# A change to a kernel

A Trainium2 kernel in Tile for eight cores. Each change is traced through the code before it is run; then its result is given, and at the end why.

## The inputs

From the reference program:

~~~python
kernel_name = 'mk_adj_preln_d2_adj_r2_c40eba'
_drawn_inputs = setup_float32
def setup_float32(seed: int=0):
    np.random.seed(seed)
    _w = jnp.asarray
    def _rec_inputs():
        import jax
        import jax.numpy as jnp
        _gk = jax.random.key(0)
        x = -0.0002037 + 1 * jax.random.normal(jax.random.fold_in(_gk, 1), (5000, 128), jnp.float32)
        _a = jax.random.bernoulli(jax.random.fold_in(_gk, 2), 0.0032, (5000, 5000))
        _af = _a.astype(jnp.float32)
        adj = _af
        return (x, adj)
    x, adj = _rec_inputs()
    def _L0_gnn_setup():
        import jax, jax.numpy as jnp
        import numpy as np
        N = 5000
        F = 128
        C = 16
        AL = 0.1
        EPS = 1e-12
        key = jax.random.key(0)
        k1, k2, k3, k4 = jax.random.split(key, 4)
        A = (jax.random.uniform(k1, (N, N)) > 0.99).astype(jnp.float32)
        x = jax.random.normal(k2, (N, F), dtype=jnp.float32)
        h0 = jax.random.normal(k3, (N, F), dtype=jnp.float32)
        labels = jax.random.randint(k4, (N,), 0, C)
        y = jax.nn.one_hot(labels, C, dtype=jnp.float32)
        return {'input': x, 'A': A, 'h0': h0, 'y': y}
    _L0_gnn_all = _L0_gnn_setup()
    _L0_gnn_in = {k: v for k, v in _L0_gnn_all.items() if k in ('h0', 'y')}
    del _L0_gnn_all
    def _L1_gnn_setup():
        import jax, jax.numpy as jnp
        import numpy as np
        N = 4096
        D = 128
        ALPHA = 0.2
        NEG_INF = -9000000000000000.0
        key = jax.random.key(0)
        k1, k2, k3, k4, k5, k6 = jax.random.split(key, 6)
        inputs = jax.random.normal(k1, (N, D), dtype=jnp.float32)
        adj = (jax.random.uniform(k2, (N, N)) < 32.0 / N).astype(jnp.float32)
        adj = jnp.maximum(adj, jnp.eye(N, dtype=jnp.float32))
        cmt_weight = jax.random.uniform(k3, (N, 1), dtype=jnp.float32)
        W = jax.random.normal(k4, (D, D), dtype=jnp.float32) * (1.0 / np.sqrt(D))
        a1 = jax.random.normal(k5, (D, 1), dtype=jnp.float32) * 0.1
        a2 = jax.random.normal(k6, (D, 1), dtype=jnp.float32) * 0.1
        return {'inputs': inputs, 'adj': adj, 'cmt_weight': cmt_weight, 'W': W, 'a1': a1, 'a2': a2}
    _L1_gnn_all = _L1_gnn_setup()
    _L1_gnn_in = {k: v for k, v in _L1_gnn_all.items() if k in ('cmt_weight', 'W', 'a1', 'a2')}
    del _L1_gnn_all
    return {'x': x, 'adj': adj, 'L0_gnn_h0': _L0_gnn_in['h0'], 'L0_gnn_y': _L0_gnn_in['y'], 'L1_gnn_cmt_weight': _L1_gnn_in['cmt_weight'], 'L1_gnn_W': _L1_gnn_in['W'], 'L1_gnn_a1': _L1_gnn_in['a1'], 'L1_gnn_a2': _L1_gnn_in['a2']}
def setup_float32(seed=0):
    import zlib
    import numpy as np
    out = dict(_drawn_inputs(seed))
    spreads = {}
    factors = {'L1_gnn_a1': 3.676}
    for name, (base, spread) in spreads.items():
        noise = np.random.default_rng([zlib.crc32(name.encode()), seed]).standard_normal(out[name].shape)
        drawn = base * np.exp(spread * noise) if base else spread * noise
        out[name] = jnp.asarray(drawn.astype(out[name].dtype))
    for name, factor in factors.items():
        out[name] = (out[name] * factor).astype(out[name].dtype)
    return out
def setup_inputs():
    return {k: jnp.asarray(v).astype(jnp.bfloat16) for k, v in setup_float32(0).items()}
~~~

## The kernel

This version passes the check below.

~~~python
import math
from contextlib import ExitStack
import concourse.bass as bass
from concourse import mybir
from concourse.libnrt import PhysicalAddress
from concourse.masks import make_identity
from concourse.replica_groups import get_dma_mask_from_physical, logical_to_physical_core_id
AF = mybir.ActivationFunctionType
ALU = mybir.AluOpType
AX = mybir.AxisListType
BF = mybir.dt.bfloat16
F32 = mybir.dt.float32
U16 = mybir.dt.uint16
ET = mybir.EngineType
N, D, C = 5000, 128, 16
NT, NB, P = 40, 5, 128
NR = 8
OWN = NB * P
LAST = N - OWN
JL = NT - NB
DUP = NT * P - N
PW = 136
HW_ = PW // 2
F0 = 40.0
RMAX = math.exp(0.8 * F0)
FSAFE = 39.0
EPS = 1e-5
TINY = 1e-30
RW = 64
E1 = 3
def input_shard_spec():
    return {}
def kernel(tc, ins, outs):
    nc = tc.nc
    V, S, G, T = nc.vector, nc.scalar, nc.gpsimd, nc.tensor
    x, adj, h0, y = ins["x"], ins["adj"], ins["L0_gnn_h0"], ins["L0_gnn_y"]
    W, a1, a2 = ins["L1_gnn_W"], ins["L1_gnn_a1"], ins["L1_gnn_a2"]
    out = outs[0]
    pid = nc.partition_id()
    base = nc.s_assert_within(pid * OWN - (pid // 7) * DUP, 0, LAST,
                              skip_runtime_bounds_check_because="4480 - 120 is the largest value, at pid 7")
    def rows(t):
        return t[bass.ds(base, OWN), :].rearrange("(b p) f -> p b f", p=P)
    with (
        tc.sbuf_pool(name="cst", bufs=1) as cst,
        tc.sbuf_pool(name="big", bufs=1) as big,
        tc.sbuf_pool(name="sml", bufs=2) as sml,
        tc.tile_pool(name="drm", bufs=1, space=bass.MemoryType.DRAM) as drm,
        ExitStack() as late,
        ExitStack() as early,
    ):
        xs = big.tile([P, NB, D], BF, name="xs")
        hown = cst.tile([P, NB, D], BF, name="hown")
        at = big.tile([P, NB, NT, P], BF, name="at")
        ph1 = early.enter_context(tc.sbuf_pool(name="ph1", bufs=1))
        h = ph1.tile([P, NT, D], BF, name="h")
        yt = cst.tile([P, NT, 32], BF, name="yt")
        wn = cst.tile([P, D], BF, name="wn")
        av = cst.tile([P, 2], BF, name="av")
        h0s = cst.tile([P, NB, D], BF, name="h0s")
        V.memset(yt[:], 0.0)
        mk = big.tile([P, NT, NB, P], BF, name="mk")
        an = mk[:].rearrange("p t b i -> p (t b i)")[:, NT * OWN - N:NT * OWN]
        with tc.manual_schedule(engines={ET.SP}):
            nc.sync.dma_start(out=xs[:], in_=rows(x))
            nc.sync.dma_start(out=yt[:, 0:JL, 0:C], in_=y[0:LAST + DUP, :].rearrange("(t p) c -> p t c", p=P))
            nc.sync.dma_start(out=yt[:, JL:NT, 0:C], in_=y[LAST:N, :].rearrange("(t p) c -> p t c", p=P))
            for lo, hi in ((0, 2048), (2048, N)):
                nc.sync.dma_start(out=an[:, lo:hi], in_=adj[bass.ds(base, P), lo:hi])
        G.dma_start(out=wn[:], in_=W[:, :])
        G.dma_start(out=av[:, 0:1], in_=a2[:, :])
        G.dma_start(out=av[:, 1:2], in_=a1[:, :])
        S.preload_act_table_set("natural_log_exp_and_others")
        def load_at(b):
            for lo, hi, c in ((0, JL, 0), (JL, NT, LAST)):
                nc.sync.dma_start_transpose(out=at[:, b, lo:hi, :], in_=adj[bass.ds(base + b * P, P), c:c + (hi - lo) * P])
        ident = cst.tile([P, P], BF, name="ident")
        tn = cst.tile([P, P], BF, name="tn")
        V.memset(tn[:], TINY * N / P)
        wide = cst.tile([P, 4 * P], BF, name="wide")
        V.memset(wide[:], 1.0)
        onesb = wide[:, 0:P]
        epst = cst.tile([P, 1], F32, name="epst")
        V.memset(epst[:], EPS)
        lnc = cst.tile([P, 2], F32, name="lnc")
        V.memset(lnc[:, 0:1], math.log(0.8))
        V.memset(lnc[:, 1:2], math.log(0.2))
        negone = cst.tile([P, 1], F32, name="negone")
        V.memset(negone[:], -1.0)
        val = cst.tile([P, NT], BF, name="val")
        V.memset(val[:], 1.0)
        V.memset(val[0:DUP, JL:JL + 1], 0.0)
        vdup = cst.tile([P, RW], BF, name="vdup")
        V.memset(vdup[:], 1.0)
        V.memset(vdup[0:DUP, :], 0.0)
        vown = cst.tile([P, NB], F32, name="vown")
        V.tensor_copy(out=vown[:], in_=val[:, bass.ds(pid * NB, NB)])
        y4 = cst.tile([P, 10, P], BF, name="y4")
        own4 = cst.tile([P, NB, P], BF, name="own4")
        wcat = cst.tile([P, D + 2], BF, name="wcat")
        xh = cst.tile([P, NB, D], F32, name="xh")
        x1 = cst.tile([P, NB, D], F32, name="x1")
        x1p = cst.tile([P, NB, D], F32, name="x1p")
        x1d = drm.tile([NB * P, D], F32, name="x1d")
        payf = [cst.tile([P, n, HW_], F32, name=f"payf{k}") for k, n in enumerate((E1, NB - E1))]
        every = [big.tile([P, NR, n, HW_], F32, name=f"every{k}") for k, n in enumerate((E1, NB - E1))]
        for t in payf:
            V.memset(t[:], 0.0)
        rrow = cst.tile([P, NB, P], BF, name="rrow")
        safe = cst.tile([1, 1], mybir.dt.int32, name="safe")
        free = at[:].rearrange("p b t i -> p (b t i)")
        gath = [free[:, 0:3072].rearrange("p (r b f) -> p r b f", r=NR, f=D),
                free[:, 3072:5120].rearrange("p (r b f) -> p r b f", r=NR, f=D)]
        gv = free[:, 5120:11520].rearrange("p (k n) -> p k n", n=NB * P)
        xwv = free[:, 11520:19200].rearrange("p (k n) -> p k n", n=NB * P)
        rlv = free[:, 19200:25600].rearrange("p (k n) -> p k n", n=NB * P)
        with tc.psum_pool(name="psA", bufs=1) as psA, tc.psum_pool(name="psS", bufs=1) as psS:
            def y_prep():
                for q0, q1 in ((0, 8), (8, 10)):
                    tp = psA.tile([P, 8, P], BF, name="acc", bufs=3)
                    for q in range(q0, q1):
                        T.transpose(tp[:, q - q0, :], yt[:, 4 * q:4 * q + 4, :].rearrange("p a c -> p (a c)"), ident[:])
                    S.activation(out=y4[:, q0:q1, :], in_=tp[:, 0:q1 - q0, :], func=AF.Copy)
                yown = cst.tile([P, NB, 4, 32], BF, name="yown")
                V.tensor_copy(out=yown[:], in_=yt[:, bass.ds(pid * NB, NB), None, :].to_broadcast([P, NB, 4, 32]))
                tp = psA.tile([P, 8, P], BF, name="acc", bufs=3)
                for b in range(NB):
                    T.transpose(tp[:, b, :], yown[:, b, :, :].rearrange("p a c -> p (a c)"), ident[:])
                S.activation(out=own4[:], in_=tp[:, 0:NB, :], func=AF.Copy)
            def w_prep():
                tp = psA.tile([P, 8, P], BF, name="acc", bufs=3)
                T.transpose(tp[:, 0, :], wn[:], ident[:])
                wt = cst.tile([P, P], BF, name="wt")
                V.tensor_copy(out=wt[:], in_=tp[:, 0, :])
                tpf = psA.tile([P, 2], F32, name="acc", bufs=3)
                T.matmul(tpf[:], lhsT=wt[:], rhs=av[:], start=True, stop=True)
                V.tensor_copy(out=wcat[:, 0:D], in_=wn[:])
                V.tensor_copy(out=wcat[:, D:D + 2], in_=tpf[:])
                T.matmul(tpf[0:1, 0:1], lhsT=wcat[:, D:D + 1], rhs=wcat[:, D:D + 1], start=True, stop=True)
                V.tensor_scalar(out=safe[:], in0=tpf[0:1, 0:1], scalar1=FSAFE * FSAFE / D, scalar2=None, op0=ALU.is_le)
            def a_prep(q):
                tp = psA.tile([P, 8, P], BF, name="acc", bufs=3)
                for k in range(8):
                    j = 8 * q + k
                    c = j * P if j < JL else LAST + (j - JL) * P
                    T.transpose(tp[:, k, :], an[:, c:c + P], ident[:])
                V.tensor_copy(out=at[:, 0, 8 * q:8 * q + 8, :], in_=tp[:])
            def warm(n):
                wm = psA.tile([P, 512], F32, name="acc", bufs=3)
                for _ in range(n):
                    T.matmul(wm[:, 0:P], lhsT=ident[:], rhs=onesb, start=True, stop=True)
            def ln_own():
                st = sml.tile([P, NB, 6], F32, name="st")
                for t in range(NB):
                    V.bn_stats(out=st[:, t, :], in_=xs[:, t, :])
                mv = sml.tile([P, 4, NB], F32, name="mv")
                s, d, m2, _ = (mv[:, k, :] for k in range(4))
                V.tensor_tensor(out=d, in0=st[:, :, 1], in1=st[:, :, 4], op=ALU.subtract)
                V.tensor_tensor(out=m2, in0=st[:, :, 2], in1=st[:, :, 5], op=ALU.add)
                V.tensor_tensor(out=s, in0=st[:, :, 1], in1=st[:, :, 4], op=ALU.add)
                V.tensor_tensor(out=d, in0=d, in1=d, op=ALU.mult)
                V.scalar_tensor_tensor(out=m2, in0=d, scalar=32.0, in1=m2, op0=ALU.mult, op1=ALU.add)
                rs = sml.tile([P, NB], F32, name="rs")
                S.activation(out=rs[:], in_=m2, func=AF.Ln, scale=1.0 / D, bias=epst[:])
                S.activation(out=rs[:], in_=rs[:], func=AF.Exp, scale=-0.5)
                V.tensor_tensor(out=rs[:], in0=rs[:], in1=vown[:], op=ALU.mult)
                nmr = sml.tile([P, NB], F32, name="nmr")
                V.scalar_tensor_tensor(out=nmr[:], in0=s, scalar=-0.5, in1=rs[:], op0=ALU.mult, op1=ALU.mult)
                for t in range(NB):
                    if t < 3:
                        V.tensor_scalar(out=hown[:, t, :], in0=xs[:, t, :], scalar1=rs[:, t:t + 1],
                                        scalar2=nmr[:, t:t + 1], op0=ALU.mult, op1=ALU.add)
                    else:
                        S.activation(out=hown[:, t, :], in_=xs[:, t, :], func=AF.Relu,
                                     scale=rs[:, t:t + 1], bias=nmr[:, t:t + 1])
                V.tensor_scalar(out=hown[:, 0:3, :], in0=hown[:, 0:3, :], scalar1=0.0, scalar2=None, op0=ALU.max)
            LAG = 3
            WARM = 5
            FILL = (8, 8, 8, 4)
            THIRDS = ((0, 3, 6), (3, 6, 18), (6, 10, 32))
            tiles = {}
            rsums = psA.tile([P, 8, RW], F32, name="rsums")
            def scores(b, t, mid=lambda: None):
                q0, q1, _ = THIRDS[t]
                ss = ph1.tile([P, 16, P], BF, name="ss", bufs=LAG + 3)
                ab = ph1.tile([P, 16, P], BF, name="ab", bufs=LAG + 1)
                tiles[b, t] = ss, ab
                sp = [psS.tile([P, 2, 4, P], F32, name=f"sp{k}") for k in range(2)]
                def half(k):
                    for q in range(q0, q1):
                        for g in range(2):
                            o = 64 * k + 32 * g
                            T.matmul(sp[k][:, g, q - q0, :], lhsT=y4[o:o + 32, q, :], rhs=own4[o:o + 32, b, :],
                                     start=True, stop=True, tile_position=(o, 0))
                    S.activation(out=ss[:, 0:4 * (q1 - q0), :].rearrange("p (q g) i -> p g q i", g=4)[:, 2 * k:2 * k + 2, :, :],
                                 in_=sp[k][:, :, 0:q1 - q0, :], func=AF.Copy)
                half(0)
                mid()
                half(1)
            def share(b, t):
                q0, q1, p0 = THIRDS[t]
                return q0, q1, p0 + 4 * (b == NB - 1 and t == 2)
            def mult(b, t):
                q0, q1, p0 = share(b, t)
                ss, ab = tiles[b, t]
                n, k = 4 * (q1 - q0), p0 - 4 * q0
                G.tensor_tensor(out=ss[:, k:n, :], in0=ss[:, k:n, :], in1=at[:, b, p0:4 * q1, :], op=ALU.mult)
                V.tensor_tensor(out=ss[:, 0:k, :], in0=ss[:, 0:k, :], in1=at[:, b, 4 * q0:p0, :], op=ALU.mult)
            def absol(b, t):
                q0, q1, _ = THIRDS[t]
                ss, ab = tiles[b, t]
                n = 4 * (q1 - q0)
                V.tensor_scalar(out=ab[:, 0:n, :].bitcast(U16), in0=ss[:, 0:n, :].bitcast(U16),
                                scalar1=0x7FFF, scalar2=None, op0=ALU.bitwise_and)
            def prod(b, t):
                q0, q1, _ = THIRDS[t]
                ss, ab = tiles[b, t]
                if t == 0:
                    tiles[b] = psA.tile([P, 512], F32, name="acc", bufs=3)
                for j in range(4 * q0, 4 * q1):
                    T.matmul(tiles[b][:, 0:D], lhsT=ss[:, j - 4 * q0, :], rhs=h[:, j, :], start=(j == 0), stop=(j == NT - 1))
            def rowsum(b, t):
                q0, q1, _ = THIRDS[t]
                ss, ab = tiles[b, t]
                for j in range(4 * q0, 4 * q1):
                    T.matmul(rsums[:, b, :], lhsT=ab[:, j - 4 * q0, :], rhs=vdup[:] if j == JL else onesb[:, 0:RW], start=(j == 0), stop=(j == NT - 1))
            def chain(b):
                cb, rsum = tiles[b], rsums[:, b, :]
                acc = cb[:, 0:D]
                wp = cb[:, D:2 * D + 2]
                usum = cb[:, 2 * D + 2:2 * D + 3]
                ztp = cb[:, 264:264 + P // 2].bitcast(BF)
                ri = sml.tile([P, 1], F32, name="ri", bufs=3)
                st = sml.tile([P, 6], F32, name="st2", bufs=3)
                mv = sml.tile([P, 2], F32, name="mv2", bufs=3)
                rs = sml.tile([P, 1], F32, name="rs2", bufs=3)
                rs8 = sml.tile([P, 2], F32, name="rs8", bufs=3)
                ln = sml.tile([P, 1], F32, name="ln", bufs=3)
                rsb = sml.tile([P, 1], BF, name="rsb", bufs=3)
                z = sml.tile([P, D], BF, name="z", bufs=3)
                zt = sml.tile([P, P], BF, name="zt", bufs=3)
                r = sml.tile([P, 1], F32, name="r", bufs=3)
                dd = sml.tile([P, 1], F32, name="dd", bufs=3)
                dg = sml.tile([P, P], BF, name="dg", bufs=NB)
                pk, bb = (0, b) if b < E1 else (1, b - E1)
                pay = payf[pk][:].bitcast(BF)
                pf = payf[pk][:, bb, D // 2 + 1:D // 2 + 4]
                def s0():
                    V.tensor_scalar(out=ri[:], in0=rsum[:, 0:1], scalar1=1e-12, scalar2=1.0 / 0.9, op0=ALU.max, op1=ALU.mult)
                def s1():
                    V.reciprocal(out=ri[:], in_=ri[:])
                def s2():
                    V.scalar_tensor_tensor(out=x1[:, b, :], in0=acc, scalar=ri[:], in1=xh[:, b, :],
                                           op0=ALU.mult, op1=ALU.add)
                    nc.sync.dma_start(out=x1d[b * P:(b + 1) * P, :], in_=x1[:, b, :])
                def s3():
                    V.bn_stats(out=st[:], in_=x1[:, b, :])
                def s4():
                    V.bn_aggr(out=mv[:], in_=st[:])
                def s4a():
                    S.activation(out=ln[:], in_=mv[:, 1:2], func=AF.Ln, bias=epst[:])
                    S.activation(out=rs[:], in_=ln[:], func=AF.Exp, scale=-0.5)
                    S.activation(out=rs8[:, 0:1], in_=ln[:], func=AF.Exp, scale=-0.5, bias=lnc[:, 0:1])
                    S.activation(out=rs8[:, 1:2], in_=ln[:], func=AF.Exp, scale=-0.5, bias=lnc[:, 1:2])
                    if b > 0:
                        S.activation(out=rsb[:], in_=ln[:], func=AF.Exp, scale=-0.5)
                def s5():
                    V.tensor_scalar(out=z[:], in0=x1[:, b, :], scalar1=mv[:, 0:1], scalar2=0.0, op0=ALU.subtract, op1=ALU.max)
                def s5a():
                    if b == 0:
                        V.tensor_tensor(out=rsb[:], in0=rs[:], in1=vown[:, b:b + 1], op=ALU.mult)
                        V.tensor_tensor(out=rs[:], in0=rs[:], in1=vown[:, b:b + 1], op=ALU.mult)
                def s6():
                    T.transpose(ztp, z[:], ident[:])
                def s6a():
                    V.tensor_copy(out=zt[:], in_=ztp)
                def s7():
                    T.matmul(wp, lhsT=zt[:], rhs=wcat[:], start=True, stop=True)
                    T.matmul(usum, lhsT=z[:], rhs=rsb[:], start=True, stop=True)
                def s7r():
                    S.activation(out=r[:], in_=wp[:, D + 1:D + 2], func=AF.Exp, scale=rs8[:, 0:1])
                def s7b():
                    S.activation(out=dd[:], in_=wp[:, D:D + 1], func=AF.Exp, scale=rs8[:, 1:2])
                    S.activation(out=pf[:, 1:2], in_=wp[:, D:D + 1], func=AF.Exp, scale=rs8[:, 0:1])
                    S.activation(out=pf[:, 0:1], in_=wp[:, D:D + 1], func=AF.Copy, scale=rs[:])
                    S.activation(out=pf[:, 2:3], in_=usum, func=AF.Copy)
                    if b > 0:
                        S.activation(out=pay[:, bb, D:D + 1], in_=dd[:], func=AF.Copy)
                def s7a():
                    V.tensor_scalar(out=pay[:, bb, 0:D], in0=wp[:, 0:D], scalar1=rs[:], scalar2=dd[:], op0=ALU.mult, op1=ALU.mult)
                    if b == 0:
                        V.tensor_scalar(out=pay[:, bb, D:D + 1], in0=dd[:], scalar1=vown[:, b:b + 1], scalar2=None, op0=ALU.mult)
                def s8():
                    V.tensor_scalar(out=r[:], in0=r[:], scalar1=RMAX, scalar2=None, op0=ALU.min)
                    V.tensor_scalar(out=dg[:], in0=ident[:], scalar1=r[:], scalar2=None, op0=ALU.mult)
                dgs.append(dg)
                return dict(s0=s0, s1=s1, s2=s2, s3=s3, s4=s4, s4a=s4a, s5=s5, s5a=s5a, s6=s6, s6a=s6a, s7=s7, s7a=s7a,
                            s7r=s7r, s7b=s7b, s8=s8)
            dgs = []
            WHEN = {(1, "v"): ["s0"], (1, "a"): ["s1"], (1, "b"): ["s2"], (1, "c"): ["s3"], (2, "v"): ["s4"], (2, "a"): ["s5"],
                    (3, "m"): ["s4a"], (3, "v"): ["s5a"], (4, "m"): ["s6"], (4, "v"): ["s6a"], (5, "m"): ["s7", "s7r", "s7b"],
                    (5, "v"): ["s8", "s7a"]}
            def run(b, *names):
                for n in names:
                    if n in steps[b]:
                        steps[b].pop(n)()
            def rows_of_r(b0, b1):
                if b0 == 0:
                    tiles["rp"] = psS.tile([P, 2, 4, P], F32, name="sp1")
                rp = tiles["rp"][:].rearrange("p g q i -> p (g q) i")
                for b in range(b0, b1):
                    T.matmul(rp[:, b, :], lhsT=onesb, rhs=dgs[b][:], start=True, stop=True)
                S.activation(out=rrow[:, b0:b1, :], in_=rp[:, b0:b1, :], func=AF.Copy)
            steps = {}
            live = {}
            def slot(i, name):
                for b, i0 in live.items():
                    if (i - i0, name) in WHEN:
                        run(b, *WHEN[i - i0, name])
            def mask(b, t):
                lo, hi = 4 * THIRDS[t][0], 4 * THIRDS[t][1]
                V.tensor_scalar(out=mk[:, lo:hi, b, :], in0=at[:, b, lo:hi, :], scalar1=0.0, scalar2=None, op0=ALU.is_gt)
            def gprep(b, eng):
                eng.tensor_tensor(out=gv[:, 0:NR, b * P:(b + 1) * P], in0=mk[:, 4::NB, b, :],
                                  in1=rrow[:, b, None, :].to_broadcast([P, NR, P]), op=ALU.mult)
                eng.tensor_tensor(out=gv[:, NR:NR + 2, b * P:(b + 1) * P], in0=mk[:, 3 * NB + 2::4 * NB, b, :],
                                  in1=rrow[:, b, None, :].to_broadcast([P, 2, P]), op=ALU.mult)
            with tc.manual_schedule(engines={ET.PE, ET.Activation, ET.DVE, ET.Pool, ET.SP}):
                make_identity(nc, ident[:])
                ln_own()
                y_prep()
                w_prep()
                a_prep(0)
                a_prep(1)
                with tc.collective(replica_groups=[list(range(8))], shared_outs=[h[:]], sems=1) as ch:
                    ch.remote_dma_broadcast_einops(h[:].rearrange("p (r b) f -> p r b f", r=NR), hown[:],
                                                   remote_sem=ch.sems[0], repeat="R p b f -> S p R b f")
                    ch.wait_inc(ch.sems[0], 16, acquire=[h[:]])
                load_at(1)
                nc.sync.dma_start(out=h0s[:], in_=rows(h0))
                for b in range(2, NB):
                    load_at(b)
                order = [(b, t) for b in range(NB) for t in range(3)]
                def send(k):
                    cc.remote_dma_broadcast_einops(every[k][:], payf[k][:], remote_sem=cc.sems[k], repeat="R p b f -> S p R b f")
                last = len(order)
                made = summed = 0
                for i in range(last + 1):
                    lag = LAG if i < 10 else 2 if i < last else 1
                    done = []
                    while made < min(i - lag + 1, last):
                        done.append(order[made])
                        made += 1
                    def mid():
                        slot(i, "m")
                        for d in done:
                            prod(*d)
                    if i < last:
                        scores(*order[i], mid=mid)
                        if i < 2:
                            for q in ((2,), (3, 4))[i]:
                                a_prep(q)
                        if i < 4:
                            warm(FILL[i])
                        while summed < i - (2 if i < 12 else 1):
                            rowsum(*order[summed])
                            summed += 1
                    else:
                        mid()
                    if i == 3:
                        V.scalar_tensor_tensor(out=xh[:], in0=h0s[:], scalar=0.1, in1=xs[:], op0=ALU.mult, op1=ALU.add)
                    slot(i, "p")
                    slot(i, "v")
                    slot(i, "e")
                    if 1 <= i < last + 1:
                        absol(*order[i - 1])
                    if i == last:
                        while summed < last:
                            rowsum(*order[summed])
                            summed += 1
                    slot(i, "a")
                    if i < last:
                        mult(*order[i])
                    slot(i, "b")
                    if 1 <= i < last + 1 and order[i - 1][0] < 4:
                        mask(*order[i - 1])
                    slot(i, "c")
                    for b, t in done:
                        if t == 2:
                            live[b], steps[b] = i, chain(b)
                    slot(i, "q")
                    if i == last - 2:
                        cc = late.enter_context(tc.collective(
                            replica_groups=[list(range(8))], shared_outs=[t[:] for t in every] + gath, sems=4))
                run(2, "s6", "s6a", "s7", "s7r", "s7b", "s8", "s7a")
                send(0)
                run(3, "s4", "s5", "s4a", "s6")
                run(4, "s0", "s1", "s2", "s3")
                run(3, "s6a")
                rows_of_r(0, 3)
                warm(8)
                gprep(0, G)
                run(4, "s4", "s5", "s4a")
                run(3, "s7", "s7r", "s7b")
                warm(4)
                mask(4, 0)
                run(4, "s6", "s6a")
                run(3, "s8", "s7a")
                warm(4)
                run(4, "s7", "s7r", "s7b")
                rows_of_r(3, 4)
                warm(8)
                run(4, "s8")
                rows_of_r(4, 5)
                run(4, "s7a")
                send(1)
                gprep(1, G)
                gprep(2, G)
                warm(14)
            nc.sync.dma_start(out=x1p[:], in_=x1d[:].rearrange("(p b) f -> p b f", b=NB))
        with tc.psum_pool(name="ps2", bufs=1, reuse_waits="tile") as ps2:
            for k in range(2):
                cc.wait_inc(cc.sems[k], 16, acquire=[every[k][:]])
            accs = [ps2.tile([P, 512], F32, name=f"accs{b}") for b in range(NB)]
            started = set()
            rr = rrow[:].rearrange("p b i -> p (b i)")
            ut = cst.tile([P, 2], F32, name="ut")
            utb = cst.tile([P, P], BF, name="utb")
            def gather_rows(w, k, r, t, bs=range(NB), stop=False):
                for b in bs:
                    T.matmul(accs[b][:, 0:D + 1], lhsT=w[:, b::NB], rhs=every[k][:].bitcast(BF)[:, r, t, 0:D + 1],
                             start=(b not in started), stop=stop)
                    started.add(b)
            def weights(w, k, r, t):
                V.tensor_scalar(out=w, in0=rr, scalar1=every[k][:, r, t, D // 2 + 2:D // 2 + 3], scalar2=1.0,
                                op0=ALU.mult, op1=ALU.max)
            def edges(k, r, t):
                return mk[:, r * NB + k * E1 + t, :, :].rearrange("p b i -> p (b i)")
            def share_out():
                own, pool, act = [], [], []
                for k, n in enumerate((E1, NB - E1)):
                    for r in range(NR):
                        for t in range(n):
                            if k * E1 + t == 4 or (k * E1 + t == 2 and r in (3, 7)):
                                act.append((k, r, t))
                            elif k * E1 + t == 1 or (k and r in (1, 4, 6)):
                                pool.append((k, r, t))
                            else:
                                own.append((k, r, t))
                ev = []
                td, tp, ta = 0, 5000, 6000
                for m, x in enumerate(act):
                    ev.append((2600 + 1500 * m if not x[0] else 3900 + 350 * m, "pem", x))
                    ta = max(ta, 4500 * x[0]) + 813
                    ev.append((ta - 813, "act", x))
                    ev.append((ta + 200, "pe", x))
                n, wait = 0, None
                def mask_last(td):
                    if wait is None:
                        return td
                    ev.append((td, "tt", wait))
                    ev.append((td + 402 + 150, "pe", wait))
                    return td + 402
                while own or pool:
                    n += 1
                    if pool and (not own or tp < td + 1500):
                        x, mine = pool.pop(0), False
                    else:
                        x, mine = own.pop(0), True
                    ev.append((td, "ts", x))
                    td = mask_last(td + 296)
                    wait = x if mine else None
                    if not mine:
                        tp = max(tp, td + 150)
                        ev.append((tp, "pool", x))
                        tp += 1349
                        ev.append((tp + 150, "pe", x))
                    if n in (1, 3, 4, 5):
                        ev.append((td, {1: "m1", 3: "m2", 4: "g3", 5: "g4"}[n], None))
                        td += 800 if n > 3 else 500
                    if n == 22:
                        ev.append((td, "u", None))
                        td += 500
                mask_last(td)
                ev.sort(key=lambda z: z[0])
                return ev
            with tc.manual_schedule(engines={ET.PE, ET.Activation, ET.DVE, ET.Pool}):
                ev = share_out()
                left = sum(e[1] == "pe" for e in ev)
                held, ends = {}, []
                nx = nr = 0
                done = set()
                for _, what, x in ev:
                    if x is None:
                        assert what != "g4" or "m2" in done
                        done.add(what)
                    if what == "ts":
                        held[x] = xwv[:, nx % 12, :]
                        nx += 1
                        weights(held[x], *x)
                    elif what in ("tt", "pool"):
                        jt = x[1] * NB + x[0] * E1 + x[2]
                        assert (jt < 12 or "m1" in done) and (jt < 24 or "m2" in done)
                        (V if what == "tt" else G).tensor_tensor(out=held[x], in0=held[x], in1=edges(*x), op=ALU.mult)
                    elif what == "act":
                        assert done >= {"g3", "g4"}
                        k, r, t = x
                        held[x] = rlv[:, nr, :]
                        nr += 1
                        S.activation(out=held[x], in_=gv[:, r if k else NR + r // 4, :], func=AF.Relu,
                                     scale=every[k][:, r, t, D // 2 + 2:D // 2 + 3], bias=negone[:])
                    elif what == "pem":
                        assert done >= {"m1", "m2"}
                        gather_rows(edges(*x), *x)
                    elif what in ("g3", "g4"):
                        gprep(int(what[1]), V)
                    elif what in ("m1", "m2"):
                        mask(4, int(what[1]))
                    elif what == "u":
                        for k in range(2):
                            V.tensor_reduce(out=ut[:, k:k + 1], in_=every[k][:, :, :, D // 2 + 3], axis=AX.XY, op=ALU.add)
                        V.tensor_tensor(out=ut[:, 0:1], in0=ut[:, 0:1], in1=ut[:, 1:2], op=ALU.add)
                        V.tensor_scalar(out=utb[:], in0=onesb, scalar1=ut[:, 0:1], scalar2=TINY, op0=ALU.mult, op1=ALU.mult)
                    else:
                        left -= 1
                        if left == 8:
                            for b in range(NB):
                                T.matmul(accs[b][:, 0:D], lhsT=utb[:], rhs=wn[:], start=False, stop=False)
                                T.matmul(accs[b][:, D:D + 1], lhsT=tn[:], rhs=onesb[:, 0:1], start=False, stop=False)
                        if left < 5:
                            ends.append((held[x], x))
                        else:
                            gather_rows(held[x], *x)
                for bs in (range(0, 3), range(3, NB)):
                    for w, x in ends:
                        gather_rows(w, *x, bs=bs, stop=w is ends[-1][0])
            rd = cst.tile([P, NB], F32, name="rd")
            with tc.manual_schedule(engines={ET.Activation, ET.DVE}):
                for k, (b0, b1) in enumerate(((0, 3), (3, 5))):
                    nu = [sml.tile([P, D], F32, name="nu", bufs=3) for _ in range(b0, b1)]
                    for b in range(b0, b1):
                        V.reciprocal(out=rd[:, b:b + 1], in_=accs[b][:, D:D + 1])
                    for b in range(b0, b1):
                        S.activation(out=nu[b - b0][:], in_=accs[b][:, 0:D], func=AF.Relu, scale=rd[:, b:b + 1])
                    for b in range(b0, b1):
                        V.tensor_tensor(out=gath[k][:, 0, b - b0, :], in0=nu[b - b0][:], in1=x1p[:, b, :], op=ALU.add)
            for arm in tc.SwitchCoreId([ET.Pool], n=128):
                rank = arm.logical % NR
                first = arm.logical - rank
                home = logical_to_physical_core_id(first, arm.node_id_4)
                for k in range(2):
                    if rank:
                        pa = PhysicalAddress.from_phys(home, node_id=arm.node_id_4)
                        cc.remote_dma(gath[k][:, rank, :, :], gath[k][:, 0, :, :], remote_sem=cc.sems[2 + k], pid=pa.pnc,
                                      routing_id=pa.rid, dma_engine_mask=get_dma_mask_from_physical(arm.pa.phys, home))
                    else:
                        come = sum(get_dma_mask_from_physical(logical_to_physical_core_id(first + r, arm.node_id_4), home).bit_count()
                                   for r in range(1, NR))
                        cc.wait_inc(cc.sems[2 + k], come, acquire=[gath[k]])
            for k, (b0, b1) in enumerate(((0, 3), (3, 5))):
                nb = b1 - b0
                eng = (nc.sync, nc.scalar)[k]
                eng.dma_start(out=out[0:7 * 640, :].rearrange("(r p b) f -> p r b f", r=7, b=NB)[:, :, b0:b1, :],
                              in_=gath[k][:, 0:7, :, :])
                eng.dma_start(out=out[LAST + DUP:N, :].rearrange("(p b) f -> p b f", b=NB)[:, b0:b1, :],
                              in_=gath[k][DUP // NB:P, 7, :, :])
        late.close()
        early.close()
        ok = nc.values_load(safe[0:1, 0:1], min_val=0, max_val=1)
        with tc.If(ok == 0):
            guarded(tc, nc, base, adj, out, x1, wcat, ident, epst, free, mk[:].rearrange("p t b i -> p (t b i)"))
def guarded(tc, nc, base, adj, out, x1, wcat, ident, epst, m1, m2):
    V, S, G, T = nc.vector, nc.scalar, nc.gpsimd, nc.tensor
    with (
        tc.sbuf_pool(name="gs", bufs=1) as gs,
        tc.sbuf_pool(name="gt", bufs=2) as gt,
        tc.psum_pool(name="gp", bufs=1) as gp,
    ):
        own = gs.tile([P, NB, HW_], F32, name="own")
        alls = gs.tile([P, NR, NB, HW_], F32, name="alls")
        res = gs.tile([P, NB, D], BF, name="res")
        allr = m1[:, 20160:25280].rearrange("p (r b f) -> p r b f", r=NR, f=D)
        f1 = gs.tile([P, NB], F32, name="f1")
        idf = gs.tile([P, P], F32, name="idf")
        V.tensor_copy(out=idf[:], in_=ident[:])
        onesf = gs.tile([P, P], F32, name="onesf")
        V.memset(onesf[:], 1.0)
        V.memset(own[:], 0.0)
        for b in range(NB):
            st = gt.tile([P, 6], F32, name="gst")
            V.bn_stats(out=st[:], in_=x1[:, b, :])
            mv = gt.tile([P, 2], F32, name="gmv")
            V.bn_aggr(out=mv[:], in_=st[:])
            rs = gt.tile([P, 1], F32, name="grs")
            S.activation(out=rs[:], in_=mv[:, 1:2], func=AF.Ln, bias=epst[:])
            S.activation(out=rs[:], in_=rs[:], func=AF.Exp, scale=-0.5)
            z = gt.tile([P, D], F32, name="gz")
            V.tensor_scalar(out=z[:], in0=x1[:, b, :], scalar1=mv[:, 0:1], scalar2=rs[:], op0=ALU.subtract, op1=ALU.mult)
            zb = gt.tile([P, D], BF, name="gzb")
            V.tensor_scalar(out=zb[:], in0=z[:], scalar1=0.0, scalar2=None, op0=ALU.max)
            tp = gp.tile([P, P], BF, name="gtp")
            T.transpose(tp[:], zb[:], ident[:])
            zt = gt.tile([P, P], BF, name="gzt")
            V.tensor_copy(out=zt[:], in_=tp[:])
            wp = gp.tile([P, D + 2], F32, name="gwp")
            T.matmul(wp[:], lhsT=zt[:], rhs=wcat[:], start=True, stop=True)
            V.tensor_copy(out=own[:].bitcast(BF)[:, b, 0:D], in_=wp[:, 0:D])
            V.tensor_copy(out=own[:, b, D // 2 + 1:D // 2 + 2], in_=wp[:, D:D + 1])
            V.tensor_copy(out=f1[:, b:b + 1], in_=wp[:, D + 1:D + 2])
        inc = nc.gpsimd.remote_dma_broadcast_local_sem_inc
        with tc.collective(replica_groups=[list(range(8))], shared_outs=[alls[:], allr], sems=4) as c:
            c.remote_dma_broadcast_einops(alls[:], own[:], remote_sem=c.sems[0], local_sem=c.sems[1],
                                          repeat="R p b f -> S p R b f")
            c.wait_inc(c.sems[1], inc, acquire_for_writing=[own[:]], block_collective=True)
            c.wait_inc(c.sems[0], 16, acquire=[alls[:]])
            f2 = m1[:, 5120:5120 + 2 * N].bitcast(F32)
            for jt in range(NT):
                dg = gt.tile([P, P], F32, name="gdg")
                V.tensor_scalar(out=dg[:], in0=idf[:], scalar1=alls[:, jt // NB, jt % NB, D // 2 + 1:D // 2 + 2],
                                scalar2=None, op0=ALU.mult)
                fp = gp.tile([P, P], F32, name="gfp")
                T.matmul(fp[:], lhsT=onesf[:], rhs=dg[:], start=True, stop=True)
                lo = jt * P if jt < JL else LAST + (jt - JL) * P
                S.activation(out=f2[:, lo:lo + P], in_=fp[:], func=AF.Copy)
            e = m2[:, 0:2 * N].bitcast(F32)
            am = m2[:, 2 * N:4 * N].bitcast(F32)
            an = m1[:, 15120:15120 + N]
            wf = m2[:, 4 * N:4 * N + NT * P]
            w = wf.rearrange("p (t i) -> p t i", i=P)
            V.memset(w, 0.0)
            for b in range(NB):
                nc.sync.dma_start(out=an, in_=adj[bass.ds(base + b * P, P), :])
                V.tensor_scalar(out=e, in0=f2, scalar1=f1[:, b:b + 1], scalar2=None, op0=ALU.add)
                V.scalar_tensor_tensor(out=e, in0=e, scalar=0.2, in1=e, op0=ALU.mult, op1=ALU.max)
                V.tensor_scalar(out=am, in0=an, scalar1=0.0, scalar2=None, op0=ALU.is_gt)
                V.tensor_tensor(out=e, in0=e, in1=am, op=ALU.mult)
                V.tensor_scalar(out=am, in0=am, scalar1=1.0, scalar2=9e15, op0=ALU.subtract, op1=ALU.mult)
                V.tensor_tensor(out=e, in0=e, in1=am, op=ALU.add)
                m = gt.tile([P, 1], F32, name="gm")
                V.tensor_reduce(out=m[:], in_=e, axis=AX.X, op=ALU.max)
                V.tensor_scalar(out=m[:], in0=m[:], scalar1=-1.0, scalar2=None, op0=ALU.mult)
                sums = gt.tile([P, 2], F32, name="gsum")
                S.activation(out=wf[:, 0:JL * P], in_=e[:, 0:JL * P], func=AF.Exp, bias=m[:],
                             accum_out=sums[:, 0:1])
                S.activation(out=wf[:, JL * P + DUP:NT * P], in_=e[:, JL * P:N], func=AF.Exp, bias=m[:],
                             accum_out=sums[:, 1:2])
                V.tensor_tensor(out=sums[:, 0:1], in0=sums[:, 0:1], in1=sums[:, 1:2], op=ALU.add)
                V.reciprocal(out=sums[:, 0:1], in_=sums[:, 0:1])
                acc = gp.tile([P, D], F32, name="gacc")
                for q in range(0, NT, 8):
                    tp = gp.tile([P, 8, P], BF, name="gtp8")
                    for k in range(8):
                        T.transpose(tp[:, k, :], w[:, q + k, :], ident[:])
                    wt = gt.tile([P, 8, P], BF, name="gwt")
                    V.tensor_copy(out=wt[:], in_=tp[:])
                    for k in range(8):
                        jt = q + k
                        T.matmul(acc[:], lhsT=wt[:, k, :], rhs=alls[:].bitcast(BF)[:, jt // NB, jt % NB, 0:D],
                                 start=(jt == 0), stop=(jt == NT - 1))
                nu = gt.tile([P, D], F32, name="gnu")
                S.activation(out=nu[:], in_=acc[:], func=AF.Relu, scale=sums[:, 0:1])
                V.tensor_tensor(out=res[:, b, :], in0=nu[:], in1=x1[:, b, :], op=ALU.add)
            c.remote_dma_broadcast_einops(allr, res[:], remote_sem=c.sems[2], local_sem=c.sems[3],
                                          repeat="R p b f -> S p R b f")
            c.wait_inc(c.sems[3], inc, acquire_for_writing=[res[:]], block_collective=True)
            c.wait_inc(c.sems[2], 16, acquire=[allr])
        nc.sync.dma_start(out=out[0:7 * 640, :].rearrange("(r b p) f -> p r b f", r=7, b=NB), in_=allr[:, 0:7, :, :])
        nc.sync.dma_start(out=out[LAST + P:N, :].rearrange("(b p) f -> p b f", p=P), in_=allr[:, 7, 1:NB, :])
        nc.sync.dma_start(out=out[LAST + DUP:LAST + P, :], in_=allr[DUP:P, 7, 0, :])
~~~

## The check

Each version is built for the chip and then run in the instruction-level simulator with its race detector on. The run must end, and the outputs must be finite and agree with the reference within bounds. A version can fail by a data race, a semaphore race, a deadlock, NaN or inf, wrong values, a read of memory that it has not written, or a refusal by the build. The simulator fills memory that was never written with NaN and refuses most reads of bytes that still belong to an earlier tile. Tile gives a tile its slot at its first write; tiles of one tag take their slots in the order in which the code first writes them, while other ready work may be reordered; a deadlock over slots is found when the kernel is built.

## Change 1, to the kernel above

~~~diff
--- before.py
+++ after.py
@@ -455,6 +455,18 @@
                     ev.append((ta - 813, "act", x))
                     ev.append((ta + 200, "pe", x))
                 n, wait = 0, None
+                early = pool[:3]
+                ta = 0
+                for x in early:
+                    ev.append((ta, "relu", x))
+                    ev.append((ta + 1626, "made", x))
+                    ta += 1626
+                pool = pool[3:]
+                for m, x in enumerate(early):
+                    tp = max(tp, 1626 * (m + 1) + 200)
+                    ev.append((tp, "pool", x))
+                    tp += 1349
+                    ev.append((tp + 150, "pe", x))
                 def mask_last(td):
                     if wait is None:
                         return td
@@ -498,6 +510,12 @@
                         held[x] = xwv[:, nx % 12, :]
                         nx += 1
                         weights(held[x], *x)
+                    elif what == "relu":
+                        k, r, t = x
+                        held[x] = xwv[:, nx % 12, :]
+                        nx += 1
+                        S.activation(out=held[x], in_=rr, func=AF.Relu, scale=every[k][:, r, t, D // 2 + 2:D // 2 + 3], bias=negone[:])
+                        S.activation(out=held[x], in_=held[x], func=AF.Copy, bias=1.0)
                     elif what in ("tt", "pool"):
                         jt = x[1] * NB + x[0] * E1 + x[2]
                         assert (jt < 12 or "m1" in done) and (jt < 24 or "m2" in done)
@@ -509,6 +527,8 @@
                         nr += 1
                         S.activation(out=held[x], in_=gv[:, r if k else NR + r // 4, :], func=AF.Relu,
                                      scale=every[k][:, r, t, D // 2 + 2:D // 2 + 3], bias=negone[:])
+                    elif what == "made":
+                        pass
                     elif what == "pem":
                         assert done >= {"m1", "m2"}
                         gather_rows(edges(*x), *x)
~~~

### Trace

1. Hunks in order.
 - Hunk 1, in `share_out`: three tiles leave `pool` as `early`. It adds "relu", "made", "pool" and "pe" events for them, resets `ta`, and advances `tp` before the main loop.
 - Hunk 2, "relu": takes an `xwv` slot by `nx % 12`. Two ScalarE activations write it, from `rr` and `every[k]`, with biases `negone` and 1.0.
 - Hunk 3, "made": does nothing.
 - No tag, PSUM bank or semaphore is added. `early` is local to `share_out`, so the outer `early.close()` still names the ExitStack.

2. Operands. The Trainium skill's ScalarE page gives `func(scale * in + bias)`, with immediate or [128,1] scale and bias. `negone` is written at set-up. `rr` is `rrow`, filled by `rows_of_r` for all five blocks. `every[0]` is acquired before this section. The second activation is an in-place Copy with an immediate bias. Together they give relu(r·s − 1) + 1 = max(r·s, 1), the value `weights` makes, with one more bf16 rounding. Operands and formula close.

3. Lists. `act` is (0,3,2), (0,7,2) and (1,r,1) for eight r, so 10. `pool` is (0,r,1) for eight r plus (1,1,0), (1,4,0), (1,6,0), so 11. `own` is 19. Total 40 "pe" events, so `left` = 40. The early tiles are (0,0,1), (0,1,1), (0,2,1), and each still gets exactly one "pe". The main loop now makes 19 + 8 = 27 trips where it made 30.

4. Early times. "relu" is at 0, 1626, 3252. `tp` = max(5000, 1826) = 5000, so "pool" events fall at 5000, 6349, 7698 and "pe" at 6499, 7848, 9197. `tp` ends at 9047.

5. Main loop by hand; "ts" starts at td.
 - n=1: ts 0, m1 at 296, td 796.
 - n=2: tt 1092, td 1494.
 - n=3: tt 1790, m2 at 2192, td 2692.
 - n=4: g3 at 3390, td 4190.
 - n=5: g4 at 4888, td 5688.
 - n=6, 7, 8: own, td 6386, 7084, 7782.
 - n=9: 9047 < 9282, pool; event 9047, pe 10546, tp 10396; td 8480.
 - n=10, 11: own, td 8776, 9474.
 - n=12: pool, pe 11895, tp 11745; td 10172.
 - n=13: own, td 10468.
 - n=14: pool, pe 13244, tp 13094; td 11166.
 - n=15, 16: own, td 11462, 12160.
 - n=17: pool, pe 14593, tp 14443; td 12858.
 - n=18: own, td 13154.
 - n=19: pool, pe 15942, tp 15792; td 13852.
 - n=20: own (15792 is not below 15352), td 14148.
 - n=21: own (not below 15648); ts 14148, tt of n=20 at 14444 with pe 14996; td 14846.
 - n=22: pool; ts 14846, tt of n=21 at 15142 with pe 15694; td 15544; pool pe 17291. "u" at 15544, td 16044.
 - n=23: pool, pe 18640. n=24: own, pe 17484. n=25: own, pe 18182. n=26: pool, pe 19989. n=27: own, pe 18880.

6. Are slots overwritten before use? Order of allocation: relu0 takes slot 0, n=1 to 3 take 1 to 3, relu1 takes 4, n=4 takes 5, relu2 takes 6, n=5 to 9 take 7 to 11, n=10 takes 0 again at 8480. Slot 0's reader was emitted at 6499. Slot 4 returns at n=14 (10468), read at 7848; slot 6 returns at n=16 (11462), read at 9197. Last trips: n=26 takes slot 4 at 17334, read at 13244. The five entries of `ends` hold slots 2, 3, 1, 5, 4, none reassigned. Reuse closes: each old read is emitted before the new write, so Tile orders them.

7. Assertions. The first "act" is at 6000, after g4 at 4888. The first "pem" is at 2600, after m2 at 2192. The early tiles have jt 1, 6, 11 and are masked at 5000 or later, after m1. At the first tt with jt ≥ 12, m2 is long past. `rlv` writes begin after m2 has read `at[:,4]`. These close.

8. Is `utb` written before it is read? The write sits under `elif what == "u":`, emitted at n = 22. The read is `T.matmul(accs[b][:, 0:D], lhsT=utb[:], rhs=wn[:], start=False, stop=False)` under `if left == 8`, reached when the 32nd "pe" has been counted. "pe" events later than 15544 are 15694 (n=21), 15942 (n=19), 17291, 17484, 18182, 18640, 18880, 19989: exactly eight. The last act "pe" is at 6000 + 10·813 + 200 = 14330, so none of those is added. The 32nd "pe" is therefore n=20's at 14996, and `left` becomes 8 there, 548 units ahead of "u".

9. Count against the passing code. There n = 5 and 6 are pool trips, and "u" lands at 14338 with 8 trips left of 30. Still to come are those eight, n=22's, n=21's at 15980 and n=18's at 14631, that is eleven. There `left` is at least 11 at "u", so its write precedes the read. The change removed three counted trips, so n = 22 comes when only eight "pe" remain, and the order flips. The two results agree with the constants 22 and 8.

10. Does any other line write `utb`? Only `utb = cst.tile(...)` and the "u" branch name it; `tile()` writes nothing. The five matmuls are traced first, so no dependency can make them wait for a later write; Tile orders that write behind them, and manual scheduling keeps the code's order on each engine. They read a tile never written; Tile has not given it a slot by a first write. `wn`, the other operand, is loaded at set-up. Whether the build or the simulator speaks first is not shown by the printed lines.

11. Weighing. The value, slot and assertion questions close. The `utb` read before its only write is fixed by the event list, so it occurs on every schedule. The forecast is a read of unwritten memory; a build refusal or NaN would be the same fault under another name.

Verdict before the run: it reads memory that it has not written, or goes out of bounds (chance of passing: 4 in 100).

### Result

The version read memory that it had not written, or went out of bounds.

~~~text
concourse.bass_interp.WorkerFailure: Worker process crashed during simulation: 1 (exit code 1), 2 (exit code 1), 3 (exit code 1), 4 (exit code 1), 5 (exit code 1), 6 (exit code 1), 7 (exit code 1), 8 (exit code 1)
Worker 1 raised RuntimeError: Attempt to read data for sbuf tensor utb_1355 (id: 133) accessed memory that's uninitialized
(The other workers' errors are in this exception's `raised`, and on stderr.)
~~~

## Trying a fix

Step 8 found this fault. The uninitialized tensor `utb` in worker 1's message is the one read under `left == 8` before "u" writes it at n = 22. With three counted trips gone, `if n == 22:` must fire three trips earlier, at 19, where eight trips remain as in the passing kernel.

~~~diff
--- before.py
+++ after.py
@@ -491,5 +491,5 @@
                         ev.append((td, {1: "m1", 3: "m2", 4: "g3", 5: "g4"}[n], None))
                         td += 800 if n > 3 else 500
-                    if n == 22:
+                    if n == 19:
                         ev.append((td, "u", None))
                         td += 500
~~~

"u" falls at 13852 with eleven "pe" events still to come; the third, at 15792, makes `left` 8, so the write of `utb` precedes its read. The later trips shift: n = 20, 23 and 26 become pool trips. The 27 trips and 40 "pe" events stay. Each `xwv` slot is still read before it returns, and the five `ends` are the tiles of n = 23 to 27, in distinct slots. The ScalarE rounding remains the main unproved risk, and it is small. Chance of passing: 90 in 100.

The patched version passed the check.

The run confirms that moving "u" to n = 19 cures the fault; the patched version was not run on a chip. All of the change stays.

"must fire three trips earlier" is too strong: at 21, "u" would fall at 14846, before 14996. "n = 20, 23 and 26 become pool trips": 23 and 26 already were. Only 20 becomes one, and 22 becomes own. "Eleven" and "the third" are miscounts: after 13852 come 14002, the last act "pe" at 14330, 14593, 15792 and eight more, so twelve "pe" events are still to come, and the fourth, at 15792, makes `left` 8. Reading at `left == 7` was another place to mend.

## Why change 1 failed

The emitted order under the manual schedule and the check's ban on unwritten reads decide it: the only write has to be emitted before the read. Before the change, eleven "pe" events still followed "u", and only the third of them made `left` 8.

A chip's result could be wrong too (not run): the code would multiply whatever bytes lie in `utb`'s place into every `accs[b][:, 0:D]`, and nothing later removes them.

The trace in hindsight. Steps 8 and 9 decided it, and a recount agrees with them. In the patched version "u" falls at 13852 with twelve "pe" events after it, one more than step 9 counts for the old loop, because the last act "pe" at 14330 now comes after "u".

Step 10 is false in "Only `utb = cst.tile(...)` and the "u" branch name it": the matmul with `lhsT=utb[:]` names it too. Only the "u" branch writes it, so the finding stands.

Step 10 left open whether the build or the simulator would speak first. The result shows that the build passed and the simulator refused the read.

To carry over. When a change to a generated event list alters how many trips a loop makes, recount every trigger tied to a trip number, such as `n == 22`, against every trigger tied to a remaining count, such as `left == 8`. Check that the write still comes before the read.
